# A change to a kernel

A Trainium2 kernel in raw Bass for eight cores. Each change is traced through the code before it is run; then its result is given, and at the end why.

## The inputs

From the reference program:

~~~python
kernel_name = 'mk_sandwich_d1_jaxref_1024_8283ee'
def setup_inputs(seed: int = 0):
    np.random.seed(seed)
    _w = jnp.asarray
    def _L0_attn_setup():
        import jax, jax.numpy as jnp
        import numpy as np
        D_MODEL = 1024
        N_HEADS = 16
        HEAD_DIM = 64
        WINDOW = 512
        ROPE_BASE = 10000.0
        def _rope_tables(L, hd, dtype):
            inv_freq = 1.0 / ROPE_BASE ** (jnp.arange(0, hd, 2, dtype=jnp.float32) / hd)
            freqs = jnp.arange(L, dtype=jnp.float32)[:, None] * inv_freq[None, :]
            cos = jnp.repeat(jnp.cos(freqs), 2, axis=-1).astype(dtype)
            sin = jnp.repeat(jnp.sin(freqs), 2, axis=-1).astype(dtype)
            return (cos, sin)
        def _rotate_half(x):
            x1 = x[..., ::2]
            x2 = x[..., 1::2]
            return jnp.stack((-x2, x1), axis=-1).reshape(x.shape)
        key = jax.random.key(seed)
        k1, k2, k3 = jax.random.split(key, 3)
        x = jax.random.normal(k1, (1, 4096, D_MODEL), jnp.float32)
        w_qkv = jax.random.normal(k2, (D_MODEL, 3 * D_MODEL), jnp.float32) * 0.02
        w_out = jax.random.normal(k3, (D_MODEL, D_MODEL), jnp.float32) * 0.02
        return {'x': x, 'w_qkv': w_qkv, 'w_out': w_out}
    _L0_attn_in = _L0_attn_setup()
    def _L0_ffn_setup():
        import jax, jax.numpy as jnp
        import numpy as np
        DIM = 1024
        def _reference_tuple_inner(x, W_r, W_k, W_v, mu_r, mu_k):
            B, T, C = x.shape
            x_prev = jnp.concatenate([jnp.zeros((B, 1, C), x.dtype), x[:, :-1, :]], axis=1)
            xr = mu_r * x + (1.0 - mu_r) * x_prev
            xk = mu_k * x + (1.0 - mu_k) * x_prev
            r = jax.nn.sigmoid(jnp.einsum('btc,dc->btd', xr, W_r))
            k = jnp.einsum('btc,dc->btd', xk, W_k)
            k_act = jnp.square(jax.nn.relu(k))
            out = r * jnp.einsum('btc,dc->btd', k_act, W_v)
            new_state = x[:, -1, :]
            return (out, new_state)
        key = jax.random.key(seed)
        ks = jax.random.split(key, 6)
        B, T, C = (8, 2048, DIM)
        x = jax.random.normal(ks[0], (B, T, C), dtype=jnp.float32)
        s = 1.0 / np.sqrt(C)
        W_r = jax.random.uniform(ks[1], (C, C), jnp.float32, -s, s)
        W_k = jax.random.uniform(ks[2], (C, C), jnp.float32, -s, s)
        W_v = jax.random.uniform(ks[3], (C, C), jnp.float32, -s, s)
        mu_r = jax.random.uniform(ks[4], (C,), jnp.float32)
        mu_k = jax.random.uniform(ks[5], (C,), jnp.float32)
        return {'x': x, 'W_r': W_r, 'W_k': W_k, 'W_v': W_v, 'mu_r': mu_r, 'mu_k': mu_k}
    _L0_ffn_in = _L0_ffn_setup()
    _d = {
        "L0_attn_x": _L0_attn_in["x"],
        "L0_attn_w_qkv": _L0_attn_in["w_qkv"],
        "L0_attn_w_out": _L0_attn_in["w_out"],
        "L0_ffn_W_r": _L0_ffn_in["W_r"],
        "L0_ffn_W_k": _L0_ffn_in["W_k"],
        "L0_ffn_W_v": _L0_ffn_in["W_v"],
        "L0_ffn_mu_r": _L0_ffn_in["mu_r"],
        "L0_ffn_mu_k": _L0_ffn_in["mu_k"],
    }
    _x0 = _d["L0_attn_x"]
    _d["L0_attn_x"] = jax.random.normal(jax.random.fold_in(jax.random.key(seed), 1), (4, 4096, 1024), dtype=_x0.dtype)
    del _x0
    return _d
~~~

## The kernel

This version passes the check below. Parts that the changes do not touch are left out, as marked.

~~~python
import numpy as np
import ml_dtypes
import concourse.bass as bass
import concourse.mybir as mybir
from concourse.bass_utils import run_bass_kernel_spmd
from contextlib import ExitStack
F32 = mybir.dt.float32
BF16 = mybir.dt.bfloat16
AF = mybir.ActivationFunctionType
ALU = mybir.AluOpType
AX = mybir.AxisListType
bfloat16 = ml_dtypes.bfloat16
D = 1024
NH = 16
HD = 64
EXT = 2560
NT = 20
QT0 = 3
NQ = NT - QT0
OUT_T = 2048
MASKV = -1e30
EPS = 1e-5
R = 8
RP = 6
SEMS = (
    "setup", "consts_on", "wk", "wv", "wq", "wo", "wff",
    "xA", "xB", "tabA", "tabB", "resA", "resB", "spA", "spB",
    "mv1", "rstd1", "xln", "mm", "emptyA", "emptyB", "nat",
    "sc", "mx", "nm", "rowE", "rowO", "st", "ex", "msk", "av", "oev",
    "mv2", "rstd2", "nb2", "t1n", "x2",
    "ld0", "ld1", "ld2", "ld3", "ld4", "ld5", "ld6", "ld7", "mv3", "rstd3", "xl2", "x2T", "mix", "mm2", "relu", "kact", "sg1", "sg2", "sig",
    "ff", "mv4", "rstd4", "nb4", "t2", "ob",
    "store0", "store1", "store2", "store3", "store4", "store5", "store6", "store7",
)
SLOT = {"x": 0, "k0": 1, "k1": 3, "q0": 5, "kt": 6, "q1": 7, "m": 28, "v0": 9, "qt": 10, "v1": 11,
        "ot": 54, "w0": 55, "w1": 57}
ALL_TILES = ("x", "k0", "k1", "kt", "v0", "v1")
S_OFF = 12
ST_OFF = 30
AV_LAG = 3
N_FIRST = -40
N_LAST = 20 * (NT - 1) + 64
def tile_at(n, off, first):
    t, rest = divmod(n - off, 20)
    return t if rest == 0 and first <= t < NT else None
def mm_units():
    order = []
    for n in range(N_FIRST, N_LAST):
        for kind, off in SLOT.items():
            t = tile_at(n, off, 0 if kind in ALL_TILES else QT0)
            if t is not None:
                order.append((kind, t))
    return {u: i for i, u in enumerate(order)}
MMI = mm_units()
def mm_no(kind, t):
    return MMI[(kind, t)] + 1
def pair_no(t, p):
    return (t - QT0) * 8 + p
def unit_at(n, lag):
    t, u = divmod(n - ST_OFF - lag, 20)
    g, kb = divmod(u, 5)
    if not QT0 <= t < NT or (t == QT0 and kb == 0):
        return None
    return t, g, kb
def unit_no(t, g, kb):
    if t == QT0:
        return g * 4 + kb - 1
    return 16 + (t - QT0 - 1) * 20 + g * 5 + kb
def mask_no(t, g, kb):
    if t == QT0:
        return g
    return 4 + (t - QT0 - 1) * 8 + g * 2 + (1 if kb == 4 else 0)
def group_no(t, g):
    return (t - QT0) * 4 + g
def rope_no(t, i):
    if t < QT0:
        return 2 * t + i
    return 6 + 4 * (t - QT0) + i
def build_nc():
    nc = bass.Bass("TRN2", target_bir_lowering=False)
    d_x = nc.dram_tensor("x_ext", [EXT, D], F32, kind="ExternalInput").ap()
    d_wqkv = nc.dram_tensor("wqkv", [D, 3 * D], F32, kind="ExternalInput").ap()
    d_wout = nc.dram_tensor("wout", [D, D], F32, kind="ExternalInput").ap()
    d_wr = nc.dram_tensor("wr", [D, D], F32, kind="ExternalInput").ap()
    d_wk = nc.dram_tensor("wk", [D, D], F32, kind="ExternalInput").ap()
    d_wv = nc.dram_tensor("wv", [D, D], F32, kind="ExternalInput").ap()
    d_tabs = nc.dram_tensor("tabs", [128, EXT], F32, kind="ExternalInput").ap()
    d_mus = nc.dram_tensor("mus", [128, 16], F32, kind="ExternalInput").ap()
    d_consts = nc.dram_tensor("consts", [128, 8], F32, kind="ExternalInput").ap()
    d_ident = nc.dram_tensor("ident", [128, 128], BF16, kind="ExternalInput").ap()
    d_mq = nc.dram_tensor("mq", [128, 5 * 640], BF16, kind="ExternalInput").ap()
    d_out = nc.dram_tensor("out", [OUT_T, D], F32, kind="ExternalOutput").ap()
    d_spill = nc.dram_tensor("x2spill", [NQ * 128, D], F32, kind="Internal").ap()
    es = ExitStack()
    S = {n: es.enter_context(nc.semaphore(n)) for n in SEMS}
    nums = sorted(h.num for h in S.values())
    rng = range(nums[0], nums[-1] + 1)
    assert len(nums) == len(rng)
    nc.all_engine_barrier()
    nc.gpsimd.dma_reset(rng)
    nc.gpsimd.sem_clear(rng)
    nc.all_engine_barrier()
    with es:
        consts = es.enter_context(nc.sbuf_tensor("sb_consts", [128, 8], F32))
        mus = es.enter_context(nc.sbuf_tensor("sb_mus", [128, 16], F32))
        ident = es.enter_context(nc.sbuf_tensor("sb_ident", [128, 128], BF16))
        wbig = es.enter_context(nc.sbuf_tensor("wbig", [128, 24 * 1024], BF16))
        CE = consts[:, 2:3]
        CH = consts[:, 3:4]
        CHALO = consts[:, 5:6]
        def wslice(base, c, lo, n):
            return wbig[:, base * 8192 + c * 1024 + lo:base * 8192 + c * 1024 + lo + n]
        with ExitStack() as p1:
            def sb(name, shape, dt):
                return p1.enter_context(nc.sbuf_tensor(name, shape, dt))
            wout_b = sb("wout_b", [128, 8 * 1024], BF16)
            kE = sb("kE", [128, 8192], BF16)
            kO = sb("kO", [128, 8192], BF16)
            v_aug = sb("v_aug", [128, R * 16 * 65], BF16)
            qE = sb("qE", [128, 2048], BF16)
            qO = sb("qO", [128, 2048], BF16)
            xb = sb("xb", [128, 2048], F32)
            tabs = sb("sb_tabs", [128, 256], F32)
            xln = sb("xln", [128, 2048], BF16)
# ... lines 125 to 135 left out
            junk = sb("junk", [128, 1280], BF16)
            nmf = sb("nmf", [128, 128], F32)
            nmb = sb("nmb", [128, 256], BF16)
            mT = sb("mT", [128, 128], BF16)
            rl = sb("rl", [128, 4], F32)
            st1 = sb("st1", [128, 32], F32)
            st2 = sb("st2", [128, 32], F32)
            PS = p1.enter_context(nc.psum_tensor("PS", [128, 4096], F32))
            PSf = PS.ap()
            PSb = PS.ap().bitcast(BF16)
            def mm_col(kind, t):
                return 3072 + (MMI[(kind, t)] % 2) * 512
            def empty_sem(kind, t):
                return S["emptyA"] if MMI[(kind, t)] % 2 == 0 else S["emptyB"]
            def empty_cnt(kind, t):
                return MMI[(kind, t)] // 2 + 1
            def wait_bank(pe, kind, t):
                i = MMI[(kind, t)]
                if i >= 2:
                    pe.wait_ge(S["emptyA"] if i % 2 == 0 else S["emptyB"], i // 2)
            def xsem(t):
                return S["xA"] if t % 2 == 0 else S["xB"]
            def tabsem(t):
                return S["tabA"] if t % 2 == 0 else S["tabB"]
            def ressem(t):
                return S["resA"] if t % 2 == 0 else S["resB"]
            def spsem(t):
                return S["spA"] if t % 2 == 0 else S["spB"]
            def odd_even_cnt(t, first):
                return 16 * ((t - first) // 2 + 1)
            def x_tile(t):
                return xb[:, (t % 2) * 1024:(t % 2) * 1024 + 1024]
            def x2_tile(t):
                return x2s[:, (t % 2) * 1024:(t % 2) * 1024 + 1024]
            def stat(tab, t, k, n):
                return tab[:, (t % 2) * 16 + k:(t % 2) * 16 + k + n]
            def s_pieces(t, odd):
                blocks = [kb for kb in range(5) if not (t == QT0 and kb == 0)]
                pieces = []
                for kb in blocks:
                    col = (896 if odd else 0) + kb * 128
                    slot = (t - 4 + kb) % R
                    if pieces:
                        kb0, col0, n0 = pieces[-1]
                        if col0 // 512 == col // 512 and (t - 4 + kb0) % R + n0 == slot:
                            pieces[-1] = (kb0, col0, n0 + 1)
                            continue
                    pieces.append((kb, col, 1))
                return pieces
            def sync_p1(sync):
                for dst, src in ((consts, d_consts), (mus, d_mus), (ident, d_ident), (mqs, d_mq)):
                    sync.dma_start(out=dst[:], in_=src).then_inc(S["setup"], 16)
                for n in range(N_FIRST, N_LAST):
# ... lines 189 to 194 left out
                    if t is not None:
                        if t >= 2:
                            done = "k1" if t - 2 < QT0 else "q1"
                            sync.wait_ge(empty_sem(done, t - 2), empty_cnt(done, t - 2))
                        sync.dma_start(out=tabs[:, (t % 2) * 128:(t % 2) * 128 + 128],
# ... lines 200 to 206 left out
                    if t is not None:
                        par = (t % 2) * 1024
                        sync.wait_ge(empty_sem("m", t), empty_cnt("m", t))
                        sync.dma_start(out=bass.AP(qE, 64 * 2048 + par, [[2048, 1], [128, 8], [1, 128]]),
                                       in_=mT[64:72, :]).then_inc(S["rowE"], 16)
                        sync.dma_start(out=bass.AP(qO, par, [[2048, 1], [128, 8], [1, 128]]),
                                       in_=mT[0:8, :]).then_inc(S["rowO"], 16)
                    t = tile_at(n, 63, QT0)
                    if t is not None:
                        sync.wait_ge(S["x2"], t - QT0 + 1)
                        sync.dma_start(out=d_spill[(t - 3) * 128:(t - 2) * 128, :], in_=x2_tile(t)).then_inc(spsem(t), 16)
            def transposes(pe, kind, t, src, base):
                col = 2 * mm_col(kind, t)
                for c in range(8):
                    last = pe.transpose(PSb[:, col + c * 128:col + (c + 1) * 128],
                                        src[:, base + c * 128:base + (c + 1) * 128], ident[:])
                last.then_inc(S["mm"], 1)
            def product(pe, kind, t, lhs, lbase, base, lo):
                col = mm_col(kind, t)
                for c in range(8):
                    last = pe.matmul(PSf[:, col:col + 512], lhs[:, lbase + c * 128:lbase + (c + 1) * 128],
                                     wslice(base, c, lo, 512), start=(c == 0), stop=(c == 7))
                last.then_inc(S["mm"], 1)
            def tensor_p1(pe):
                pe.wait_ge(S["setup"], 64)
                pe.wait_ge(S["consts_on"], 2)
                for n in range(N_FIRST, N_LAST):
                    unit = unit_at(n, 0)
                    if unit is not None:
                        t, g, kb = unit
                        no = unit_no(t, g, kb)
                        if g == 0 and kb == (1 if t == QT0 else 0):
                            pe.wait_ge(S["rowE"], 16 * (t - QT0 + 1))
                            pe.wait_ge(S["rowO"], 16 * (t - QT0 + 1))
                        if no >= 2:
                            pe.wait_ge(S["ex"], no - 1)
                        for i in range(4):
                            kk, qq = (kO, qO) if i % 2 else (kE, qE)
                            p = 2 * g + i // 2
                            kc = p * 1024 + ((t - 4 + kb) % R) * 128
                            qc = (t % 2) * 1024 + p * 128
                            last = pe.matmul(PSf[:, 1536 + (no % 2) * 512 + i * 128:1536 + (no % 2) * 512 + (i + 1) * 128],
                                             kk[:, kc:kc + 128], qq[:, qc:qc + 128], start=True, stop=True)
                        last.then_inc(S["st"], 1)
                    t = tile_at(n, SLOT["x"], 0)
                    if t is not None:
                        wait_bank(pe, "x", t)
                        pe.wait_ge(S["xln"], t + 1)
                        transposes(pe, "x", t, xln, (t % 2) * 1024)
                    t = tile_at(n, SLOT["k0"], 0)
                    if t is not None:
                        if t == 0:
                            pe.wait_ge(S["wk"], 64)
                        wait_bank(pe, "k0", t)
                        pe.wait_ge(empty_sem("x", t), empty_cnt("x", t))
                        product(pe, "k0", t, xlt, (t % 2) * 1024, 1, 0)
                    t = tile_at(n, SLOT["k1"], 0)
                    if t is not None:
                        wait_bank(pe, "k1", t)
                        product(pe, "k1", t, xlt, (t % 2) * 1024, 1, 512)
                    t = tile_at(n, SLOT["q0"], QT0)
                    if t is not None:
                        if t == QT0:
                            pe.wait_ge(S["wq"], 64)
                        wait_bank(pe, "q0", t)
                        product(pe, "q0", t, xlt, (t % 2) * 1024, 0, 0)
                    t = tile_at(n, SLOT["kt"], 0)
                    if t is not None:
                        wait_bank(pe, "kt", t)
                        pe.wait_ge(S["nat"], rope_no(t, 1) + 1)
                        transposes(pe, "kt", t, knat, 0)
                    t = tile_at(n, SLOT["q1"], QT0)
                    if t is not None:
                        wait_bank(pe, "q1", t)
                        product(pe, "q1", t, xlt, (t % 2) * 1024, 0, 512)
                    t = tile_at(n, SLOT["m"], QT0)
                    if t is not None:
                        wait_bank(pe, "m", t)
                        pe.wait_ge(S["nm"], t - QT0 + 1)
                        col = 2 * mm_col("m", t)
                        pe.transpose(PSb[:, col:col + 128], nmb[:, (t % 2) * 128:(t % 2) * 128 + 128],
                                     ident[:]).then_inc(S["mm"], 1)
                    t = tile_at(n, SLOT["v0"], 0)
                    if t is not None:
                        if t == 0:
                            pe.wait_ge(S["wv"], 64)
                        wait_bank(pe, "v0", t)
                        product(pe, "v0", t, xlt, (t % 2) * 1024, 2, 0)
                    t = tile_at(n, SLOT["qt"], QT0)
                    if t is not None:
                        wait_bank(pe, "qt", t)
                        pe.wait_ge(S["nat"], rope_no(t, 3) + 1)
                        transposes(pe, "qt", t, qnat, 0)
                    t = tile_at(n, SLOT["v1"], 0)
                    if t is not None:
                        wait_bank(pe, "v1", t)
                        product(pe, "v1", t, xlt, (t % 2) * 1024, 2, 512)
                    t = tile_at(n, SLOT["ot"], QT0)
                    if t is not None:
                        wait_bank(pe, "ot", t)
                        pe.wait_ge(S["oev"], group_no(t, 3) + 1)
                        transposes(pe, "ot", t, onat, 0)
                    for h, kind in enumerate(("w0", "w1")):
                        t = tile_at(n, SLOT[kind], QT0)
                        if t is not None:
                            if t == QT0:
                                pe.wait_ge(S["wo"], 64)
                            wait_bank(pe, kind, t)
                            pe.wait_ge(empty_sem("ot", t), empty_cnt("ot", t))
                            col = mm_col(kind, t)
                            for c in range(8):
                                last = pe.matmul(PSf[:, col:col + 512], oTs[:, c * 128:(c + 1) * 128],
                                                 wout_b[:, c * 1024 + h * 512:c * 1024 + h * 512 + 512],
                                                 start=(c == 0), stop=(c == 7))
                            last.then_inc(S["mm"], 1)
                    for p in range(8):
                        t = tile_at(n, S_OFF + 2 * p, QT0)
                        if t is not None:
                            if p == 0:
                                pe.wait_ge(empty_sem("kt", t), empty_cnt("kt", t))
                                pe.wait_ge(empty_sem("qt", t), empty_cnt("qt", t))
                            if pair_no(t, p) > 0:
                                pe.wait_ge(S["mx"], pair_no(t, p))
                            qc = (t % 2) * 1024 + p * 128
                            for odd in range(2):
                                kk, qq = (kO, qO) if odd else (kE, qE)
                                for kb, col, nb in s_pieces(t, odd):
                                    kc = p * 1024 + ((t - 4 + kb) % R) * 128
                                    last = pe.matmul(PSf[:, col:col + nb * 128], qq[:, qc:qc + 128],
                                                     kk[:, kc:kc + nb * 128], start=True, stop=True)
                            last.then_inc(S["sc"], 1)
                    unit = unit_at(n, AV_LAG)
                    if unit is not None:
                        t, g, kb = unit
                        no = unit_no(t, g, kb)
                        first = kb == (1 if t == QT0 else 0)
                        if kb == 4 or (kb == 0 and t > QT0):
                            pe.wait_ge(S["msk"], mask_no(t, g, kb) + 1)
                        else:
                            pe.wait_ge(S["ex"], no + 1)
                        if first:
                            if g == 0:
                                pe.wait_ge(empty_sem("v1", t), empty_cnt("v1", t))
                            if group_no(t, g) > 0:
                                pe.wait_ge(S["oev"], group_no(t, g))
                        for i in range(4):
                            vc = ((t - 4 + kb) % R) * 1040 + (4 * g + i) * 65
                            last = pe.matmul(PSf[:, 2560 + i * 65:2560 + (i + 1) * 65],
                                             Pb[:, (no % RP) * 512 + i * 128:(no % RP) * 512 + (i + 1) * 128],
                                             v_aug[:, vc:vc + 65],
                                             start=(first and i == 0), stop=(kb == 4 and i == 3))
                        last.then_inc(S["av"], 1)
            def rope(ve, kind, t, i):
                no = rope_no(t, i)
                base = mm_col(kind, t)
                toff = (no % 2) * 512
                tb = (t % 2) * 128
                if no >= 2:
                    ve.wait_ge(S["nat"], no - 1)
                ve.wait_ge(S["mm"], mm_no(kind, t))
                ve.tensor_tensor(bass.AP(tmpA, toff, [[1024, 128], [64, 8], [32, 2], [1, 32]]),
                                 bass.AP(PS, base, [[4096, 128], [64, 8], [32, 2], [1, 32]]),
                                 bass.AP(tabs, tb, [[256, 128], [0, 8], [0, 2], [1, 32]]), ALU.mult)
                ve.tensor_tensor(bass.AP(tmpB, toff, [[1024, 128], [64, 8], [32, 2], [1, 32]]),
                                 bass.AP(PS, base + 32, [[4096, 128], [64, 8], [-32, 2], [1, 32]]),
                                 bass.AP(tabs, tb + 64, [[256, 128], [0, 8], [32, 2], [1, 32]]),
                                 ALU.mult).then_inc(empty_sem(kind, t), 1)
            def vector_p1(ve):
                ve.memset(kE[64:128, :], 0.0)
                ve.memset(kO[0:64, :], 0.0)
                ve.memset(qE[64:128, :], 0.0)
                ve.memset(qO[0:64, :], 0.0)
                ve.memset(nmf[:], 0.0)
                ve.memset(nmb[:], 0.0)
                ve.drain()
                ve.memset(kE[64:65, :], 1.0)
                ve.memset(kO[0:1, :], 1.0).then_inc(S["consts_on"], 1)
                ve.memset(bass.AP(v_aug, 64, [[R * 1040, 128], [65, R * 16], [1, 1]]), 1.0).then_inc(S["consts_on"], 1)
                ve.wait_ge(S["setup"], 64)
                for n in range(N_FIRST, N_LAST):
                    for i, kind in ((0, "k0"), (1, "k1"), (2, "q0"), (3, "q1")):
                        t = tile_at(n, SLOT[kind], 0 if i < 2 else QT0)
                        if t is not None:
                            if i == 0:
                                ve.wait_ge(tabsem(t), odd_even_cnt(t, 0))
                            rope(ve, kind, t, i)
                    t = tile_at(n, SLOT["m"], QT0)
                    if t is not None:
                        col = 2 * mm_col("m", t)
                        ve.wait_ge(S["mm"], mm_no("m", t))
                        if t > QT0:
                            ve.wait_ge(S["rowE"], 16 * (t - QT0))
                            ve.wait_ge(S["rowO"], 16 * (t - QT0))
                        ve.tensor_copy(mT[:], PSb[:, col:col + 128]).then_inc(empty_sem("m", t), 1)
                    for p in range(8):
                        t = tile_at(n, S_OFF + 2 * p, QT0)
                        if t is not None:
                            lo = 128 if t == QT0 else 0
                            mcol = (t - 4 if 4 <= t <= 7 else 4) * 640
                            ve.wait_ge(S["sc"], pair_no(t, p) + 1)
                            if pair_no(t, p) > 0:
                                ve.wait_ge(S["mx"], pair_no(t, p))
                            ve.tensor_tensor_reduce(out=junk[:, lo:640], in0=PSf[:, lo:640],
                                                    in1=mqs[:, mcol + lo:mcol + 640], scale=-1.0, scalar=3e38,
                                                    op0=ALU.add, op1=ALU.min, accum_out=nmf[:, 64 + p:65 + p])
                            ve.tensor_tensor_reduce(out=junk[:, 640 + lo:1280], in0=PSf[:, 896 + lo:1536],
                                                    in1=mqs[:, mcol + lo:mcol + 640], scale=-1.0, scalar=3e38,
                                                    op0=ALU.add, op1=ALU.min, accum_out=nmf[:, p:p + 1]).then_inc(S["mx"], 1)
                            if p == 7:
                                par = (t % 2) * 128
                                ve.wait_ge(S["mx"], pair_no(t, p) + 1)
                                ve.tensor_tensor(nmb[:, par:par + 128], nmf[:], nmb[:, par:par + 128],
                                                 ALU.add).then_inc(S["nm"], 1)
                    unit = unit_at(n, AV_LAG)
                    if unit is not None and unit[2] == 4:
                        t, g, kb = unit
                        ve.wait_ge(S["av"], unit_no(t, g, 4) + 1)
                        ve.reciprocal(rl[:], bass.AP(PS, 2560 + 64, [[4096, 128], [65, 4]]))
                        ve.drain()
                        if g == 0 and t > QT0:
                            ve.wait_ge(S["mm"], mm_no("ot", t - 1))
                        ve.tensor_tensor(bass.AP(onat, g * 256, [[1024, 128], [64, 4], [1, 64]]),
                                         bass.AP(PS, 2560, [[4096, 128], [65, 4], [1, 64]]),
                                         bass.AP(rl, 0, [[4, 128], [1, 4], [0, 64]]), ALU.mult).then_inc(S["oev"], 1)
                    t = tile_at(n, -9, 0)
                    if t is not None:
                        ve.wait_ge(xsem(t), odd_even_cnt(t, 0))
                        ve.bn_stats(stat(st1, t, 0, 6), x_tile(t)[:, 0:512])
                        ve.bn_stats(stat(st1, t, 6, 6), x_tile(t)[:, 512:1024])
                        ve.drain()
                        ve.bn_aggr(stat(st1, t, 12, 2), stat(st1, t, 0, 12)).then_inc(S["mv1"], 1)
                    t = tile_at(n, -5, 0)
                    if t is not None:
                        ve.wait_ge(S["rstd1"], t + 1)
                        if t >= 2:
                            ve.wait_ge(S["mm"], mm_no("x", t - 2))
                        ve.tensor_scalar(xln[:, (t % 2) * 1024:(t % 2) * 1024 + 1024], x_tile(t), stat(st1, t, 12, 1),
                                         stat(st1, t, 14, 1), ALU.subtract, ALU.mult).then_inc(S["xln"], 1)
                    t = tile_at(n, 56, QT0)
                    if t is not None:
                        ve.wait_ge(empty_sem("w0", t), empty_cnt("w0", t))
                        ve.bn_stats(stat(st2, t, 0, 6), t1[:, 0:512])
                    t = tile_at(n, 58, QT0)
                    if t is not None:
                        ve.wait_ge(empty_sem("w1", t), empty_cnt("w1", t))
                        ve.bn_stats(stat(st2, t, 6, 6), t1[:, 512:1024])
                        ve.drain()
                        ve.bn_aggr(stat(st2, t, 12, 2), stat(st2, t, 0, 12)).then_inc(S["mv2"], 1)
                    t = tile_at(n, 60, QT0)
                    if t is not None:
                        ve.wait_ge(S["rstd2"], t - QT0 + 1)
                        ve.scalar_tensor_tensor(stat(st2, t, 15, 1), stat(st2, t, 12, 1), -1.0, stat(st2, t, 14, 1),
                                                ALU.mult, ALU.mult).then_inc(S["nb2"], 1)
            def rstd_of(sc, tab, t, done):
                sc.activation(stat(tab, t, 14, 1), stat(tab, t, 13, 1), AF.Ln, bias=CE, scale=1.0)
                sc.drain()
                sc.activation(stat(tab, t, 14, 1), stat(tab, t, 14, 1), AF.Exp, bias=0.0, scale=CH).then_inc(S[done], 1)
            def scalar_p1(sc):
                sc.wait_ge(S["setup"], 64)
                for n in range(N_FIRST, N_LAST):
                    unit = unit_at(n, 0)
                    if unit is not None:
                        t, g, kb = unit
                        no = unit_no(t, g, kb)
                        sc.wait_ge(S["st"], no + 1)
                        if no >= RP:
                            sc.wait_ge(S["av"], no - RP + 1)
                        halo = 4 <= t <= 7 and t - 4 + kb < 4
                        sc.activation(Pb[:, (no % RP) * 512:(no % RP) * 512 + 512],
                                      PSf[:, 1536 + (no % 2) * 512:2048 + (no % 2) * 512], AF.Exp,
                                      bias=CHALO if halo else 0.0, scale=0.125).then_inc(S["ex"], 1)
                    t = tile_at(n, SLOT["x"], 0)
                    if t is not None:
                        col = 2 * mm_col("x", t)
                        sc.wait_ge(S["mm"], mm_no("x", t))
                        sc.activation(xlt[:, (t % 2) * 1024:(t % 2) * 1024 + 1024], PSb[:, col:col + 1024],
                                      AF.Copy).then_inc(empty_sem("x", t), 1)
                    t = tile_at(n, SLOT["kt"], 0)
                    if t is not None:
                        col = 2 * mm_col("kt", t)
                        sc.wait_ge(S["consts_on"], 2)
                        sc.wait_ge(S["mm"], mm_no("kt", t))
                        sc.activation(bass.AP(kE, (t % R) * 128, [[8192, 64], [1024, 8], [1, 128]]),
                                      PSb[0:64, col:col + 1024].rearrange("p (c f) -> p c f", c=8), AF.Copy)
                        sc.activation(bass.AP(kO, 64 * 8192 + (t % R) * 128, [[8192, 64], [1024, 8], [1, 128]]),
                                      PSb[64:128, col:col + 1024].rearrange("p (c f) -> p c f", c=8),
                                      AF.Copy).then_inc(empty_sem("kt", t), 1)
                    for h, kind in enumerate(("v0", "v1")):
                        t = tile_at(n, SLOT[kind], 0)
                        if t is not None:
                            col = mm_col(kind, t)
                            sc.wait_ge(S["mm"], mm_no(kind, t))
                            sc.activation(bass.AP(v_aug, (t % R) * 1040 + h * 520, [[R * 1040, 128], [65, 8], [1, 64]]),
                                          PSf[:, col:col + 512].rearrange("p (h d) -> p h d", h=8),
                                          AF.Copy).then_inc(empty_sem(kind, t), 1)
                    t = tile_at(n, SLOT["qt"], QT0)
                    if t is not None:
                        col = 2 * mm_col("qt", t)
                        par = (t % 2) * 1024
                        sc.wait_ge(S["mm"], mm_no("qt", t))
                        sc.activation(qE[0:64, par:par + 1024], PSb[0:64, col:col + 1024], AF.Copy)
                        sc.activation(qO[64:128, par:par + 1024], PSb[64:128, col:col + 1024],
                                      AF.Copy).then_inc(empty_sem("qt", t), 1)
                    t = tile_at(n, SLOT["ot"], QT0)
                    if t is not None:
                        col = 2 * mm_col("ot", t)
                        sc.wait_ge(S["mm"], mm_no("ot", t))
                        sc.activation(oTs[:], PSb[:, col:col + 1024], AF.Copy).then_inc(empty_sem("ot", t), 1)
                    for h, kind in enumerate(("w0", "w1")):
                        t = tile_at(n, SLOT[kind], QT0)
                        if t is not None:
                            col = mm_col(kind, t)
                            sc.wait_ge(S["mm"], mm_no(kind, t))
                            if t > QT0 and h == 0:
                                sc.wait_ge(S["x2"], t - QT0)
                            sc.activation(t1[:, h * 512:h * 512 + 512], PSf[:, col:col + 512],
                                          AF.Copy).then_inc(empty_sem(kind, t), 1)
                    t = tile_at(n, -8, 0)
# ... lines 525 to 536 left out
            def weight_load(gp, dst, src, sem):
                for c in range(4):
                    gp.dma_start(out=dst[:, 2 * c:2 * c + 2, :], in_=src[:, 2 * c:2 * c + 2, :]).then_inc(S[sem], 16)
            def gpsimd_p1(gp):
# ... lines 541 to 547 left out
                for n in range(N_FIRST, N_LAST):
                    unit = unit_at(n, 0)
                    if unit is not None:
# ... lines 551 to 554 left out
                        if kb == 0:
                            gp.wait_ge(S["ex"], no + 1)
                            gp.affine_select(out=pv, in_=pv, pattern=[[0, 4], [-1, 128]], compare_op=ALU.is_gt,
                                             fill=0.0, base=0, channel_multiplier=1).then_inc(S["msk"], 1)
                        if kb == 4:
                            gp.wait_ge(S["ex"], no + 1)
                            gp.affine_select(out=pv, in_=pv, pattern=[[0, 4], [1, 128]], compare_op=ALU.is_ge,
                                             fill=0.0, base=0, channel_multiplier=-1).then_inc(S["msk"], 1)
                    for i, kind in ((0, "k0"), (1, "k1"), (2, "q0"), (3, "q1")):
                        t = tile_at(n, SLOT[kind], 0 if i < 2 else QT0)
                        if t is not None:
                            no = rope_no(t, i)
                            toff = (no % 2) * 512
                            dst = knat if i < 2 else qnat
                            gp.wait_ge(empty_sem(kind, t), empty_cnt(kind, t))
                            if i == 0 and t > 0:
# ... lines 571 to 573 left out
                            gp.tensor_tensor(dst[:, (i % 2) * 512:(i % 2) * 512 + 512], tmpA[:, toff:toff + 512],
                                             tmpB[:, toff:toff + 512], ALU.add).then_inc(S["nat"], 1)
                    t = tile_at(n, 62, QT0)
                    if t is not None:
                        gp.wait_ge(S["t1n"], t - QT0 + 1)
                        gp.wait_ge(ressem(t), odd_even_cnt(t, QT0))
                        gp.tensor_tensor(x2_tile(t), x2_tile(t), t1[:], ALU.add).then_inc(S["x2"], 1)
                    t = tile_at(n, SLOT["v1"], 0)
                    if t == NT - 1:
# ... lines 583 to 591 left out
        with ExitStack() as p2:
            def sb(name, shape, dt):
                return p2.enter_context(nc.sbuf_tensor(name, shape, dt))
# ... lines 595 to 605 left out
            PS2 = p2.enter_context(nc.psum_tensor("PS2", [128, 4096], F32))
            PF = PS2.ap()
            PB2 = PS2.ap().bitcast(BF16)
            def ld_tile(i):
                return x2t[:, (i % 8) * 1024:(i % 8) * 1024 + 1024]
            def ld_sem(i):
                return S["ld%d" % (i % 8)]
            def store_sem(g):
                return S["store%d" % (g % 8)]
            def sp2sem(i):
                return S["spA"] if (i + 3) % 2 == 0 else S["spB"]
            def stat2(tab, i, k, n):
                return tab[:, (i % 2) * 16 + k:(i % 2) * 16 + k + n]
            def unit2(s, kind, i):
                return s * 24 + {"k": i, "r": 8 + i, "v": 16 + i}[kind]
            UNITS = ([("k", i) for i in range(8)] +
                     [("r", 0), ("r", 1), ("r", 2), ("r", 3), ("v", 0), ("v", 1), ("r", 4), ("r", 5),
                      ("v", 2), ("v", 3), ("r", 6), ("r", 7), ("v", 4), ("v", 5), ("v", 6), ("v", 7)])
            POS = {u: i for i, u in enumerate(UNITS)}
            def pos2(s, kind, i):
                return s * 24 + POS[(kind, i)]
            def bank2(s, kind, i):
                return (pos2(s, kind, i) % 6) * 512
            def owner(pos):
                s, i = divmod(pos, 24)
                kind, j = UNITS[i]
                return s, kind, j
            def sync_p2(sync):
                for i in range(17):
                    if i >= 8:
                        if i == 8:
                            sync.wait_ge(S["xl2"], 1)
                        else:
                            sync.wait_ge(store_sem(i - 9), 16 * ((i - 9) // 8 + 1))
                    sync.wait_ge(sp2sem(i), 16 * (i // 2 + 1))
# ... lines 641 to 651 left out
            def turn_x2(pe, i):
                pe.wait_ge(S["xl2"], i + 1)
                if i >= 2:
                    pe.wait_ge(S["x2T"], i - 1)
                col = 2 * (3072 + (i % 2) * 512)
                for c in range(8):
                    last = pe.transpose(PB2[:, col + c * 128:col + (c + 1) * 128],
                                        xl2[:, (i % 2) * 1024 + c * 128:(i % 2) * 1024 + (c + 1) * 128], ident[:])
                last.then_inc(S["mm"], 1)
            def free_bank2(pe, pos):
                if pos >= 6:
                    s, kind, j = owner(pos - 6)
                    if kind == "k":
                        pe.wait_ge(S["kact"], s * 8 + j + 1)
                    if kind == "r":
                        pe.wait_ge(S["sg1"], s * 8 + j + 1)
                    if kind == "v":
                        pe.wait_ge(S["ff"], s * 8 + j + 1)
            def tensor_p2(pe):
# ... lines 671 to 674 left out
                for s in range(4):
                    xo = (s % 2) * 4096
                    for i, (kind, j) in enumerate(UNITS):
# ... lines 678 to 680 left out
                        if kind == "k":
                            if j == 0:
                                pe.wait_ge(S["mix"], s + 1)
                            for c in range(8):
                                last = pe.matmul(PF[:, col:col + 512], wslice(0, c, j * 128, 128),
                                                 xkT[:, xo + c * 512:xo + c * 512 + 512], start=(c == 0), stop=(c == 7))
                        if kind == "r":
                            o, h = divmod(j, 2)
                            for c in range(8):
                                last = pe.matmul(PF[:, col:col + 512],
                                                 xrT[:, xo + c * 512 + o * 128:xo + c * 512 + o * 128 + 128],
                                                 wslice(1, c, h * 512, 512), start=(c == 0), stop=(c == 7))
                        if kind == "v":
# ... lines 694 to 696 left out
                            for c in range(8):
                                last = pe.matmul(PF[:, col:col + 512],
                                                 kaT[:, c * 512 + o * 128:c * 512 + o * 128 + 128],
                                                 wslice(2, c, h * 512, 512), start=(c == 0), stop=(c == 7))
                        last.then_inc(S["mm2"], 1)
                        if s < 3 and i in (2, 4, 6, 8):
                            turn_x2(pe, 5 + 4 * s + (i - 2) // 2)
            def ln3(ve, i):
                ve.wait_ge(ld_sem(i), 16 * (i // 8 + 1))
                ve.bn_stats(stat2(st3, i, 0, 6), ld_tile(i)[:, 0:512])
                ve.bn_stats(stat2(st3, i, 6, 6), ld_tile(i)[:, 512:1024])
                ve.drain()
                ve.bn_aggr(stat2(st3, i, 12, 2), stat2(st3, i, 0, 12)).then_inc(S["mv3"], 1)
            def norm3(ve, i):
                ve.wait_ge(S["rstd3"], i + 1)
                if i >= 2:
                    ve.wait_ge(S["mm"], mm_no("w1", NT - 1) + i - 1)
                ve.tensor_scalar(xl2[:, (i % 2) * 1024:(i % 2) * 1024 + 1024], ld_tile(i), stat2(st3, i, 12, 1),
                                 stat2(st3, i, 14, 1), ALU.subtract, ALU.mult).then_inc(S["xl2"], 1)
            def carry(ve, s):
                cur = (s % 2) * 4160
                prv = ((s - 1) % 2) * 4160
                ve.wait_ge(S["x2T"], 1 + 4 * s)
                ve.tensor_copy(bass.AP(x2T, cur + 7, [[8320, 128], [520, 8], [1, 1]]),
                               bass.AP(x2T, prv + 519, [[8320, 128], [520, 8], [1, 1]]))
            def mix_diff(ve, s):
                cur = (s % 2) * 4160
                ve.wait_ge(S["x2T"], 5 + 4 * s)
                ve.drain()
                ve.tensor_tensor(bass.AP(dbuf, 0, [[4096, 128], [512, 8], [1, 512]]),
                                 bass.AP(x2T, cur + 8, [[8320, 128], [520, 8], [1, 512]]),
                                 bass.AP(x2T, cur + 7, [[8320, 128], [520, 8], [1, 512]]), ALU.subtract)
                ve.drain()
            def mix_chunk(ve, s, c):
                cur = (s % 2) * 4160
                xo = (s % 2) * 4096
                xp = bass.AP(x2T, cur + c * 520 + 7, [[8320, 128], [1, 512]])
                if s >= 2 and c == 0:
                    ve.wait_ge(S["mm2"], pos2(s - 2, "r", 7) + 1)
                ve.scalar_tensor_tensor(xrT[:, xo + c * 512:xo + c * 512 + 512], dbuf[:, c * 512:(c + 1) * 512],
                                        mus[:, c:c + 1], xp, ALU.mult, ALU.add)
                last = ve.scalar_tensor_tensor(xkT[:, xo + c * 512:xo + c * 512 + 512], dbuf[:, c * 512:(c + 1) * 512],
                                               mus[:, 8 + c:9 + c], xp, ALU.mult, ALU.add)
                if c == 7:
                    last.then_inc(S["mix"], 1)
            def ff_out(ve, s, j):
                g, h = divmod(s * 8 + j, 2)
# ... lines 744 to 756 left out
            def nb4(ve, g):
                ve.wait_ge(S["rstd4"], g + 1)
                ve.scalar_tensor_tensor(stat2(st4, g, 15, 1), stat2(st4, g, 12, 1), -1.0, stat2(st4, g, 14, 1),
                                        ALU.mult, ALU.mult).then_inc(S["nb4"], 1)
# ... lines 761 to 787 left out
            def rstd2(sc, tab, i, done):
                sc.activation(stat2(tab, i, 14, 1), stat2(tab, i, 13, 1), AF.Ln, bias=CE, scale=1.0)
                sc.drain()
                sc.activation(stat2(tab, i, 14, 1), stat2(tab, i, 14, 1), AF.Exp, bias=0.0, scale=CH).then_inc(S[done], 1)
            def x2T_out(sc, i):
# ... lines 793 to 795 left out
                if i == 0:
                    sc.activation(bass.AP(x2T, 7, [[8320, 128], [520, 8], [1, 1]]), src[:, :, 127:128],
                                  AF.Copy).then_inc(S["x2T"], 1)
                else:
                    s, o = divmod(i - 1, 4)
                    if s >= 2:
# ... lines 802 to 804 left out
            def kact_out(sc, s, j):
                col = bank2(s, "k", j)
                sc.wait_ge(S["mm2"], pos2(s, "k", j) + 1)
                sc.activation(PF[:, col:col + 512], PF[:, col:col + 512], AF.Relu).then_inc(S["relu"], 1)
                sc.wait_ge(S["relu"], s * 8 + j + 1)
                if s > 0 and j == 0:
                    sc.wait_ge(S["mm2"], pos2(s - 1, "v", 7) + 1)
                sc.activation(kaT[:, j * 512:(j + 1) * 512], PF[:, col:col + 512], AF.Square).then_inc(S["kact"], 1)
            def sig_out(sc, s, j):
                no = s * 8 + j
                col = bank2(s, "r", j)
                r = rb[:, (no % 4) * 512:(no % 4) * 512 + 512]
                sc.wait_ge(S["mm2"], pos2(s, "r", j) + 1)
                if no >= 4:
                    sc.wait_ge(S["ff"], no - 3)
                sc.activation(r, PF[:, col:col + 512], AF.Exp, bias=0.0, scale=-1.0).then_inc(S["sg1"], 1)
                sc.wait_ge(S["sg1"], no + 1)
                sc.activation(r, r, AF.Ln, bias=1.0, scale=1.0).then_inc(S["sg2"], 1)
                sc.wait_ge(S["sg2"], no + 1)
                sc.activation(r, r, AF.Exp, bias=0.0, scale=-1.0).then_inc(S["sig"], 1)
            def t2_out(sc, g):
                fo = (g % 2) * 1024
                sc.wait_ge(S["mv4"], g + 1)
                rstd2(sc, st4, g, "rstd4")
                sc.wait_ge(S["nb4"], g + 1)
                sc.activation(ffb[:, fo:fo + 1024], ffb[:, fo:fo + 1024], AF.Identity, bias=stat2(st4, g, 15, 1),
                              scale=stat2(st4, g, 14, 1)).then_inc(S["t2"], 1)
# ... lines 832 to 855 left out
            def gpsimd_p2(gp):
                for g in range(16):
                    fo = (g % 2) * 1024
                    gp.wait_ge(S["t2"], g + 1)
                    gp.tensor_tensor(ld_tile(g + 1), ld_tile(g + 1), ffb[:, fo:fo + 1024], ALU.add).then_inc(S["ob"], 1)
            with nc.Block() as block:
                block.sync(sync_p2)
# ... lines 863 to 892 left out
def _consts_for(half):
    consts = np.zeros((128, 8), np.float32)
    consts[:, 2] = EPS
    consts[:, 3] = -0.5
    consts[:, 5] = 0.0 if half else MASKV
    return consts
def _tabs_for(pos):
    p = np.maximum(pos, 0).astype(np.float64)
    inv_freq = 1.0 / 10000.0 ** (np.arange(0, HD, 2, dtype=np.float64) / HD)
    fr = p[:, None] * inv_freq[None, :]
    cos = np.cos(fr)
    sin = np.sin(fr)
    t = np.zeros((EXT, 128), np.float32)
    t[:, 0:32] = cos
    t[:, 32:64] = cos
    t[:, 64:96] = -sin
    t[:, 96:128] = sin
    return t
def _tabs_sbufmajor(t):
    out = np.zeros((128, EXT), np.float32)
    for j in range(NT):
        out[:, j * 128:(j + 1) * 128] = t[j * 128:(j + 1) * 128, :]
    return out
def _mq_for(half):
    ii = np.arange(128)
    first = np.where(ii[None, :] >= ii[:, None] + 1, 0.0, MASKV).astype(np.float32)
    diag = np.where(ii[None, :] <= ii[:, None], 0.0, MASKV).astype(np.float32)
    out = np.zeros((128, 5, 640), np.float32)
    out[:, :, 0:128] = first[:, None, :]
    out[:, :, 512:640] = diag[:, None, :]
    if half == 0:
        for q in range(4):
            out[:, q, 0:(4 - q) * 128] = MASKV
    return out.reshape(128, 5 * 640).astype(bfloat16)
def kernel(L0_attn_x, L0_attn_w_qkv, L0_attn_w_out, L0_ffn_W_r, L0_ffn_W_k,
# ... lines 928 to 939 left out
    for core in range(8):
        b, half = core // 2, core % 2
        if half == 0:
            x_ext = np.concatenate([np.zeros((512, D), np.float32), x[b, 0:2048]], axis=0)
        else:
            x_ext = np.ascontiguousarray(x[b, 1536:4096])
        in_maps.append({
            "x_ext": x_ext,
            "wqkv": sh["wqkv"], "wout": sh["wout"],
            "wr": sh["wr"], "wk": sh["wk"], "wv": sh["wv"],
            "tabs": (tabs_o if half else tabs_e),
            "mus": sh["mus"], "consts": _consts_for(half),
            "ident": sh["ident"],
            "mq": (mq_o if half else mq_e),
        })
    nc = build_nc()
    res = run_bass_kernel_spmd(nc, in_maps, core_ids=list(range(8)))
    out = np.zeros((4, 4096, D), np.float32)
    for core in range(8):
# ... lines 959 to 962 left out
~~~

## The check

Each version is built for the chip and then run in the instruction-level simulator with its race detector on. The run must end, and the outputs must be finite and agree with the reference within bounds. A version can fail by a data race, a semaphore race, a deadlock, NaN or inf, wrong values, a read of memory that it has not written, or a refusal by the build. The simulator fills memory that was never written with NaN and refuses most reads of bytes that still belong to an earlier tile.

## Change 1, to the kernel above

~~~diff
--- before.py
+++ after.py
@@ -26,7 +26,7 @@
     "setup", "consts_on", "wk", "wv", "wq", "wo", "wff",
     "xA", "xB", "tabA", "tabB", "resA", "resB", "spA", "spB",
     "mv1", "rstd1", "xln", "mm", "emptyA", "emptyB", "nat",
-    "sc", "mx", "nm", "rowE", "rowO", "st", "ex", "msk", "av", "oev",
+    "sc", "scE", "mx", "nm", "rowE", "rowO", "st", "ex", "msk", "av", "oev",
     "mv2", "rstd2", "nb2", "t1n", "x2",
     "ld0", "ld1", "ld2", "ld3", "ld4", "ld5", "ld6", "ld7", "mv3", "rstd3", "xl2", "x2T", "mix", "mm2", "relu", "kact", "sg1", "sg2", "sig",
     "ff", "mv4", "rstd4", "nb4", "t2", "ob",
@@ -328,12 +328,24 @@
                             if pair_no(t, p) > 0:
                                 pe.wait_ge(S["mx"], pair_no(t, p))
                             qc = (t % 2) * 1024 + p * 128
-                            for odd in range(2):
-                                kk, qq = (kO, qO) if odd else (kE, qE)
-                                for kb, col, nb in s_pieces(t, odd):
+                            even, odd = s_pieces(t, 0), s_pieces(t, 1)
+                            even = even[-1:] + even[:-1]
+                            odd = odd[1:] + odd[:1] if t > QT0 else odd
+                            for i in range(max(len(even), len(odd))):
+                                if i < len(even):
+                                    kb, col, nb = even[i]
                                     kc = p * 1024 + ((t - 4 + kb) % R) * 128
-                                    last = pe.matmul(PSf[:, col:col + nb * 128], qq[:, qc:qc + 128],
-                                                     kk[:, kc:kc + nb * 128], start=True, stop=True)
+                                    last = pe.matmul(PSf[:, col:col + nb * 128], qE[0:64, qc:qc + 128],
+                                                     kE[0:64, kc:kc + nb * 128], start=True, stop=True)
+                                    if i == 0:
+                                        last.then_inc(S["scE"], 1)
+                                if i < len(odd):
+                                    kb, col, nb = odd[i]
+                                    kc = p * 1024 + ((t - 4 + kb) % R) * 128
+                                    if kb == 0:
+                                        pe.wait_ge(S["scE"], pair_no(t, p) + 1)
+                                    last = pe.matmul(PSf[:, col:col + nb * 128], qO[64:128, qc:qc + 128],
+                                                     kO[64:128, kc:kc + nb * 128], start=True, stop=True)
                             last.then_inc(S["sc"], 1)
                     unit = unit_at(n, AV_LAG)
                     if unit is not None:
@@ -415,8 +427,7 @@
                             if p == 7:
                                 par = (t % 2) * 128
                                 ve.wait_ge(S["mx"], pair_no(t, p) + 1)
-                                ve.tensor_tensor(nmb[:, par:par + 128], nmf[:], nmb[:, par:par + 128],
-                                                 ALU.add).then_inc(S["nm"], 1)
+                                ve.tensor_copy(nmb[:, par:par + 128], nmf[:]).then_inc(S["nm"], 1)
                     unit = unit_at(n, AV_LAG)
                     if unit is not None and unit[2] == 4:
                         t, g, kb = unit
~~~

### Trace

1. The hunks in order.
 - `SEMS` gains `scE`, one more semaphore.
 - In `tensor_p1`, the score matmuls of each pair read `qE[0:64]`/`kE[0:64]` and `qO[64:128]`/`kO[64:128]` instead of all 128 rows. Even and odd pieces alternate, both lists are rotated, the first even piece increments `scE`, and the odd piece with `kb == 0` waits on it. The PSUM columns are 0:640 and 896:1536, banks 0, 1 and 2.
 - In `vector_p1`, the write of `nmb` changes from `nmf + nmb` to a copy of `nmf`.

2. Semaphore allocation. `S` is built from `SEMS`, so `S["scE"]` exists. `nums` and `rng` come from the handles, so the start-up clear covers it. `SEMS` stays well under 100 names, against the 256 on the core, of which some are reserved. No other printed line names `scE`, so its only incrementer is PE.

3. Do the scores and the running `nmb` still agree in value? Before, `kE[64:65]` was 1 and row 64 of `qE` at parity t%2 held the negated maximum of tile t-2, call it m_old. The score was s + m_old, `nmf` was -max(s) - m_old, and adding the old `nmb` restored -max(s). With rows 0:64 only, the score is plain s, `nmf` is -max(s), and the copy gives the same target. `kO` row 0 and `qO` row 0 behave alike for odd heads. Both halves of the correction go together, so neither sign nor magnitude is off.

4. Do the row halves hold the right data? `kt` writes `bass.AP(kE, (t % R) * 128, [[8192, 64], ...])` from `PSb[0:64]`, and `kO` from partition 64. `qt` writes `qE[0:64]` and `qO[64:128]`. Those are the rows now contracted; the dropped rows were zero or the bias row. The probability matmuls in `unit_at(n, 0)` still use all 128 rows and so still add the fresh maximum row delivered by `rowE`/`rowO`. The score waits on the `kt` and `qt` empty semaphores at p == 0 remain, so every row read is written first.

5. Operand legality. Both operands of the even product start at partition 0, both of the odd product at 64, with K = 64 and M = 128. Starts at 0 and 64 are permitted row positions, and the output starts at PSUM partition 0. The largest N is 4*128 = 512. Each piece stays in one bank because `s_pieces` merges only when `col0 // 512 == col // 512`.

6. Different row tiles may run at once and must not write one bank together; the Trainium skill's PSUM page calls this a collision. Which banks are shared?
 - Even kb 0..3 lie at 0:512, bank 0. Even kb 4 is at 512:640, bank 1.
 - Odd kb 0 is at 896:1024, bank 1. Odd kb 1..4 are at 1024:1536, bank 2.
 Only even kb 4 and odd kb 0 meet, in bank 1.

7. The rotations by hand.
 - t = 3: blocks 1..4, slots 0..3. Even is [(1,128,3), (4,512,1)], rotated to kb 4 first. Odd is [(1,1024,4)], not rotated, and has no bank 1 piece. Issue: E4, O1-4, E1-3. No wait is needed, and `scE` reaches 1 to 8 over the eight pairs.
 - t = 4: slots 0..4. Even becomes [kb 4, kb 0-3]; odd becomes [kb 1-4, kb 0]. Issue: E4 with `scE` to 9, O1-4, E0-3, wait `scE` >= 9 (`pair_no(4,0) + 1` = 9), O0. The wait needs exactly E4 of this pair.
 - t = 8: start slot 4. Even is [4, 0-3]. Odd kb 1-3 take slots 5..7 and kb 4 takes slot 0, so odd is [1-3, 4, 0] and O0 is last.
 - t = 11: start slot 7. Even splits into kb 0 and kb 1-3, giving [4, 0, 1-3]; odd is [1-4, 0]. Issue: E4, O1-4, E0, wait, O0, E1-3. O0 is in bank 1 and E1-3 in bank 0.
 - t = 19, the last tile, has start slot 7 as well; for p = 7 the wait is 136 = `pair_no(19,7) + 1`.
 In every case the first even piece is kb 4 alone, since column 512 opens a new bank, and odd kb 0 is alone, since column 1024 does.

8. Can E4 of the next pair meet O0 of the previous one in bank 1? PE waits `mx >= pair_no(t, p)` before the new pair. Vector raises `mx` only after `sc`, which sits on the final matmul of the old pair. At t = 11 that matmul is E1-3, in the other row tile from O0. Does its completion cover O0? The Trainium skill's tensor engine page states that matmuls of concurrent tiles start and end in program order, and that one increment on the last tile's matmul is sound. So `sc` covers O0, and Vector's read of bank 1 as well.

9. Can the new PE wait hang or be met wrongly? E4 is ahead of the wait in the same stream and depends on nothing behind it. The target `pair_no + 1` equals the number of increments issued so far; a later increment is issued only after the wait passes. All increments come from one engine in order. No cycle and no ambiguous count arises.

10. PE neighbours. Probability units write banks 3 and 4, the AV product bank 5, and transposes and projections banks 6 and 7. None writes banks 0..2, so a full-array matmul overlapping a 64-row tile shares no bank with it. Each score piece has `start=True` and no later accumulation, so a cleared bit in bank 1 harms nothing: E4's data stays readable, as E4 precedes O0 in both versions.

11. The `nmb` copy. It reads fp32 and writes bf16, both SBUF, over [128, 128]. The wait `mx >= pair_no + 1` before it is kept and covers both accumulator outputs. The other columns of `nmf` are zeroed by the memset. The old parity half was read by the `m` transpose of t-2, and Vector itself waited on `mm_no("m", t - 2)` earlier in its stream. The next overwrite of `nmf` is held by an `sc` wait, and PE waited for `nm` at the `m` transpose before it issued those scores. Dropping a read adds no hazard.

12. Do narrower score reads remove an order for the `rowE` write? That DMA waits for the `m` transpose and its copy, which follow `nm` of tile t. Probability reads of t-2 end at n = 20t + 9, before the scores at 20t + 12, so `sc`, `mx` and `nm` cover them. The left-out part of `sync_p1` is not needed for this chain.

13. Weighing. No fault was met. The riskiest new access is odd kb 0 into bank 1 beside even kb 4 from another row tile; `pe.wait_ge(S["scE"], pair_no(t, p) + 1)` closes it, and the `mx` wait closes it across pairs. The remaining doubt is how strictly the detector treats `sc` across row tiles, where the stated completion order supports the code. The forecast is a pass.

Verdict before the run: it passes the check (chance of passing: 88 in 100).

### Result

The version passed the check. It also gave the right result on a Trainium2 chip.

## Why change 1 passed

A near version failed with a data race:

~~~text
PsumBankConflict: PSUM bank conflict (core 0): PE WRITE(PS) and the earlier PE WRITE(PS) both use PSUM bank 1, partitions 0-31, and nothing orders them: the earlier instruction is PE instruction #322 and engine PE is only synchronized with PE instructions through #305. PSUM collision: two Tensor Engine matmuls from different row tiles (stationary operands at SBUF partitions 0 and 64, tiling mode 64x128) write the same PSUM bank quadrant (partitions 0-127 and 0-127) without ordering. The PE array runs different row tiles of one tiling mode concurrently; on trn2 this is NRT error 1004 (PSUM_COLLISION) at 4 or more fp32 columns per matmul and silently wrong sums at 1-2 columns.
[cut]
~~~

From that version to this one:

~~~diff
--- before.py
+++ after.py
@@ -27,5 +27,5 @@
     "xA", "xB", "tabA", "tabB", "resA", "resB", "spA", "spB",
     "mv1", "rstd1", "xln", "mm", "emptyA", "emptyB", "nat",
-    "sc", "mx", "nm", "rowE", "rowO", "st", "ex", "msk", "av", "oev",
+    "sc", "scE", "mx", "nm", "rowE", "rowO", "st", "ex", "msk", "av", "oev",
     "mv2", "rstd2", "nb2", "t1n", "x2",
     "ld0", "ld1", "ld2", "ld3", "ld4", "ld5", "ld6", "ld7", "mv3", "rstd3", "xl2", "x2T", "mix", "mm2", "relu", "kact", "sg1", "sg2", "sig",
@@ -333,10 +333,18 @@
                             odd = odd[1:] + odd[:1] if t > QT0 else odd
                             for i in range(max(len(even), len(odd))):
-                                for hi, pieces, kk, qq in ((0, even, kE, qE), (64, odd, kO, qO)):
-                                    if i < len(pieces):
-                                        kb, col, nb = pieces[i]
-                                        kc = p * 1024 + ((t - 4 + kb) % R) * 128
-                                        last = pe.matmul(PSf[:, col:col + nb * 128], qq[hi:hi + 64, qc:qc + 128],
-                                                         kk[hi:hi + 64, kc:kc + nb * 128], start=True, stop=True)
+                                if i < len(even):
+                                    kb, col, nb = even[i]
+                                    kc = p * 1024 + ((t - 4 + kb) % R) * 128
+                                    last = pe.matmul(PSf[:, col:col + nb * 128], qE[0:64, qc:qc + 128],
+                                                     kE[0:64, kc:kc + nb * 128], start=True, stop=True)
+                                    if i == 0:
+                                        last.then_inc(S["scE"], 1)
+                                if i < len(odd):
+                                    kb, col, nb = odd[i]
+                                    kc = p * 1024 + ((t - 4 + kb) % R) * 128
+                                    if kb == 0:
+                                        pe.wait_ge(S["scE"], pair_no(t, p) + 1)
+                                    last = pe.matmul(PSf[:, col:col + nb * 128], qO[64:128, qc:qc + 128],
+                                                     kO[64:128, kc:kc + nb * 128], start=True, stop=True)
                             last.then_inc(S["sc"], 1)
                     unit = unit_at(n, AV_LAG)
~~~

The riskiest place is PSUM bank 1. Even `kb` 4 writes columns 512:640 and odd `kb` 0 writes 896:1024, so both land there. The even product reads `kE[0:64]` and the odd one `kO[64:128]`, which puts them in different row tiles. The PSUM page states that different row tiles may not access one bank at the same time and that software must order them.

`even[-1:] + even[:-1]` issues even `kb` 4 first, and it increments `scE`. Before odd `kb` 0, `pe.wait_ge(S["scE"], pair_no(t, p) + 1)` waits for that completion: 9 for t = 4, p = 0. At t = 3 there is no odd `kb` 0 and no wait is needed. Between pairs, the `mx` wait follows Vector's reads, which follow `sc`.

The near version has the same rotation but neither the increment nor the wait. Its message names bank 1, stationary operands at partitions 0 and 64, and PE synchronized only through #305 while the earlier write is #322. Bank 1 is the only bank that the even and odd pieces share, and `mx` separates pairs, so the two writes are likely even `kb` 4 and odd `kb` 0 of one pair. Spacing in the issue order did not count as ordering; the semaphore wait did. The near version on a chip: not run.

The trace in hindsight. The forecast was right. Steps 6 to 9 decided it: bank 1 is the one shared bank, the `scE` wait orders its two writers within a pair, and the `mx` wait orders them across pairs. The numbers recount correctly: 9 at t = 4, p = 0; 136 at t = 19, p = 7; split pieces from start slot 7 at t = 11. The doubt in step 13, whether the detector accepts `sc` on E1-3 as covering O0 in the other row tile, is settled for the checker by the pass. The right result on a chip agrees with it but does not prove the order. Step 12 left part of `sync_p1` aside and rests on printed lines.

To carry over. When full-height matmuls are split into products on different partition halves of the array, list the PSUM banks each half writes, and require a semaphore wait or an explicit drain between every two writes from different row tiles of one tiling mode that share a bank quadrant; issue order or other matmuls in between do not replace it.
